# A change to a kernel

A Trainium2 kernel in raw Bass. Each change is traced through the code before it is run; then its result is given, and at the end why.

## The inputs

From the reference program:

~~~python
kernel_name = 'mk_adj_ffn_d2_adj_256_98c791'
~~~

The reference program's inputs, by name, type and shape:

~~~text
x: float32 [64, 256, 256]
adj: float32 [64, 256, 256]
nodemask: float32 [64, 256]
L0_gnn_W: float32 [256, 256]
L0_gnn_b: float32 [256]
L0_ffn_sW1: float32 [256, 256]
L0_ffn_sb1: float32 [256]
L0_ffn_sW2: float32 [256, 128]
L0_ffn_sb2: float32 [128]
L0_ffn_sW3: float32 [128, 256]
L0_ffn_sb3: float32 [256]
L0_ffn_eW1: float32 [4, 256, 128]
L0_ffn_eb1: float32 [4, 128]
L0_ffn_eW2: float32 [4, 128, 64]
L0_ffn_eb2: float32 [4, 64]
L0_ffn_eW3: float32 [4, 64, 256]
L0_ffn_eb3: float32 [4, 256]
L0_ffn_gW: float32 [256, 4]
L0_ffn_gb: float32 [4]
L1_gnn_W: float32 [256, 256]
L1_gnn_b: float32 [256]
L1_ffn_router_w: float32 [8, 256]
L1_ffn_w1: float32 [8, 256, 256]
L1_ffn_b1: float32 [8, 256]
L1_ffn_w2: float32 [8, 256, 256]
L1_ffn_b2: float32 [8, 256]
~~~

## The kernel

This version passes the check below. Parts that the changes do not touch are left out, as marked.

~~~python
from contextlib import ExitStack
import numpy as np
import concourse.bass as bass
from concourse import mybir
fp32 = mybir.dt.float32
f32r = mybir.dt.float32r
bf16 = mybir.dt.bfloat16
i32 = mybir.dt.int32
ALU = mybir.AluOpType
ACT = mybir.ActivationFunctionType
AX = mybir.AxisListType
P = 128
GRAPHS, N, D = 64, 256, 256
TOK = GRAPHS * N
T = 4
PT = T * P
PAIRS = GRAPHS // 2
RING = 4
KD = D // P
E0, E1 = 4, 8
EH1, EH2 = 128, 64
# ... lines 22 to 24 left out
CAP = TOK + P
# ... lines 26 to 30 left out
C_ID, C_TRI, C_SEL, C_MH, C_ML = 0, 128, 256, 512, 513
C_REV8, C_REV4, C_CAP, C_TOK, C_J, C_PAD = 514, 522, 526, 526 + R, 530 + R, 530 + R + NJ
C_POW = C_PAD + ROW
C_ALL = C_POW + PACK
# ... lines 35 to 62 left out
BANK, USE, HI_USE, USES, HI_USES = {}, {}, {}, [0] * 8, [0] * 8
for _j, _b in JOBS:
    USES[_b] += 1
    BANK[_j], USE[_j] = _b, USES[_b]
    if _j in SPLIT:
        HI_USES[_b] += 1
        HI_USE[_j] = HI_USES[_b]
W0 = {}
_at = 0
for _n, _c in [("g0", KD * D), ("g1", KD * D), ("sW1", KD * D), ("eW1", E0 * KD * EH1), ("sW2", KD * P), ("eW2", E0 * P),
               ("sW3", D), ("eW3", 2 * D), ("gW", KD * E0)]:
# ... lines 74 to 81 stand in the diff
    bias_parts = nc.dram_tensor("bias_parts", (2, 2 * E1, D), fp32, kind="Internal").ap()
    ctx = ExitStack()
    with ctx:
        def sem(name):
            return ctx.enter_context(nc.semaphore(name))
        def keep(name, shape, dt=fp32, stack=ctx):
            return stack.enter_context(nc.sbuf_tensor(name, shape, dt))
        cst = keep("cst", [P, C_ALL])
        ones_r = keep("ones_r", [P, PT], f32r)
        id_r = keep("id_r", [P, P], f32r)
        sel_r = keep("sel_r", [P, 2 * P], f32r)
        tri_b = keep("tri_b", [P, P], bf16)
# ... lines 94 to 104 stand in the diff
        minus_half = keep("minus_half", [P, 16])
# ... lines 106 to 112 left out
        idx = [keep(f"idx_{s}", [P, 2, T], i32) for s in range(2)]
# ... lines 114 to 120 stand in the diff
        otmp = keep("otmp", [16, D], fp32, stage_stack)
        mb_stage = keep("mb_stage", [2 * E1, D], fp32, stage_stack)
        mb_hi = keep("mb_hi", [2 * E1, D], f32r, stage_stack)
        mb_lo = keep("mb_lo", [2 * E1, D], f32r, stage_stack)
        stage_stack.close()
        A = ExitStack()
        def ka(name, shape, dt=fp32):
            return keep(name, shape, dt, A)
        xnY = ka("xnY", [P, T, D])
        xThY, xTlY = ka("xThY", [P, KD, PT], f32r), ka("xTlY", [P, KD, PT], f32r)
        ThY, TlY = ka("ThY", [P, T, D], f32r), ka("TlY", [P, T, D], f32r)
        xnB = ka("xnB", [P, T, D])
        xThB, xTlB = ka("xThB", [P, KD, PT], f32r), ka("xTlB", [P, KD, PT], f32r)
# ... lines 134 to 140 left out
        xThA, xTlA = ka("xThA", [P, KD, PT], f32r), ka("xTlA", [P, KD, PT], f32r)
# ... lines 142 to 154 left out
        ch = {n: ka("ch_" + n, [P, 2 * T, E1]) for n in ("lg", "key", "ex", "pr", "r1", "oh1", "r2", "oh2", "msk", "w", "c")}
# ... lines 156 to 165 left out
        def kc(name, shape, dt=fp32):
            return keep(name, shape, dt, C)
        WC = 2 * KD * D
# ... lines 169 to 186 left out
        ps = [ctx.enter_context(nc.psum_tensor(f"bank{b}", [P, 512], fp32)) for b in range(8)]
        bank_full = [sem(f"bank_full{b}") for b in range(8)]
        hi_done = [sem(f"hi_done{b}") for b in range(8)]
# ... lines 190 to 196 stand in the diff
        var_ready = {q: sem("var_ready" + q) for q in "0123"}
        rstd_ready = {q: sem("rstd_ready" + q) for q in "0123"}
        xn_ready = {q: sem("xn_ready" + q) for q in "0123"}
        nb_steps = sem("power_steps")
        scale_ready = sem("scale_ready")
        x1_ready, x3_ready = sem("x1_ready"), sem("x3_ready")
        shift_ready, exp_ready, diff_ready, exp2_ready, cb_ready = (sem(s) for s in ("shift_ready", "exp_ready", "diff_ready", "exp2_ready", "cb_ready"))
        gated, gh_ready = sem("gated"), sem("gh_ready")
        mask_ready, idx_ready = sem("mask_ready"), sem("idx_ready")
        choice_steps, dz_ready = sem("choice_steps"), sem("dz_ready")
        pow_ready = {q: sem("pow_ready" + q) for q in "0123"}
        st_ready, mv_ready = {q: sem("st_ready" + q) for q in "0123"}, {q: sem("mv_ready" + q) for q in "0123"}
        scattered = [sem(f"scattered{s}") for s in range(2)]
        last_scattered = [sem(f"last_scattered{r}") for r in range(2)]
        counts_ready, padded, table_ready = sem("counts_ready"), sem("padded"), sem("table_ready")
# ... lines 212 to 220 left out
        dve_setup, act_steps, a_done, b_steps, mb_steps = (sem(n) for n in ("dve_setup", "act_steps", "a_done", "b_steps", "mb_steps"))
        b1_clear = sem("b1_clear")
        mask_turned, mask_loaded, held = sem("mask_turned"), sem("mask_loaded"), sem("held")
        block = ctx.enter_context(nc.Block())
        def val(n, per, k):
            turn, a_turn, first = n
            return first * per + k if a_turn == 0 else turn * (a_turn * per) + (first * per + k)
# ... lines 228 to 232 left out
            return bass.ds(val(n, per, 0), count)
# ... lines 234 to 239 stand in the diff
            eng.sem_inc(held, 1)
# ... lines 241 to 289 left out
        def _(sp):
            sp.dma_start(cst[:, :], a["consts"]).then_inc(misc, 16)
            sp.dma_start(mask_rows[:, :], a["nodemask"]).then_inc(mask_loaded, 16)
# ... lines 293 to 310 stand in the diff
                rows = rows_of(n, PT, PT)
                sp.dma_start(x[slot(n)][:, :, :], a["x"][rows, :].rearrange("(t p) f -> p t f", p=P)).then_inc(x_loaded[slot(n)], 16)
            def load_adj(n):
# ... lines 314 to 327 stand in the diff
                for h in range(4):
                    experts = mstage[:, h * quarter * WC:(h + 1) * quarter * WC].rearrange("p (e w k n) -> p e w k n", e=quarter, w=2, k=KD)
                    for w, name in enumerate(("w1", "w2")):
                        for e in range(quarter):
                            sp.dma_start(experts[:, e, w, :, :], kp(a[name][h * quarter + e])).then_inc(mw_loaded[h], 16)
            def step(k):
# ... lines 334 to 343 left out
                if starts(k):
                    if active(d):
# ... lines 346 to 351 stand in the diff
                for row in loaded(mybir.EngineType.SP, cnt_i, r * E1, E1, E1 * CAP):
                    sp.dma_start(routed[r][bass.ds(row, P), :], fillers).then_inc(padded, 16)
# ... lines 354 to 358 left out
            sp.wait_ge(mb_kept, 2 * 16)
            sp.wait_ge(b1_clear, 1)
            for i, row in enumerate((0, 1)):
                sp.dma_start(b1r[row:row + 1, :].bitcast(fp32), bias_parts[i].rearrange("(a e) n -> a (e n)", a=1)).then_inc(m_loaded, 16)
            sp.wait_ge(padded, (R + E1) * 16)
# ... lines 364 to 378 left out
        def _(act):
            def freed(job, n, ins):
                ins.then_inc(bank_free[BANK[job]], 1)
            def full(job, n):
                act.wait_ge(bank_full[BANK[job]], val(n, USES[BANK[job]], USE[job]))
# ... lines 384 to 389 stand in the diff
                    t = 2 * gph + i
                    ins = nc.scalar.activation(dst[:, t, :], ps[BANK[job]][:, i * D:(i + 1) * D], ACT.Copy, scale=d[:, t:t + 1])
                ins.then_inc(hi_done[BANK[job]], 1)
            def expert_out(i, n):
                job = f"EP{i}"
                full(job, n)
                nc.scalar.activation(ef[:, i, :], ps[BANK[job]][:, :], ACT.Relu, bias=eb2[:, i:i + 1]).then_inc(bank_free[BANK[job]], 1)
            def conv_out(job, n, dst, gph, d):
# ... lines 398 to 401 left out
                ins.then_inc(bank_free[BANK[job]], 1)
            def norm(n, q, src, dst):
                act.wait_ge(rstd_ready[q], val(n, 1, 1))
                for t in range(T):
                    ins = nc.scalar.activation(dst[:, t, 0:D], src[:, t, :], ACT.Identity, scale=rs[q][:, t:t + 1], bias=rs[q][:, 12 + t:13 + t])
                ins.then_inc(xn_ready[q], 1)
            def degrees(n):
                act.wait_ge(adj_loaded[slot(n, 2)], adj_value(n))
# ... lines 410 to 418 stand in the diff
            def router_in(n, i):
                job = f"xT3k{i}"
                full(job, n)
                nc.scalar.activation(xT3[:, i, :], ps[BANK[job]][:, :], ACT.Copy).then_inc(bank_free[BANK[job]], 1)
            def weights_high(h):
                quarter = E1 // 4
                act.wait_ge(mw_loaded[h], 16 * 2 * quarter)
                cols = slice(h * quarter * WC, (h + 1) * quarter * WC)
                nc.scalar.activation(w1h[:, cols], mstage[:, cols], ACT.Copy).then_inc(mw_hi, 1)
            def step(k):
                a, b, c, d, nxt = k, ago(k, 1), ago(k, 2), ago(k, 3), ago(k, -1)
                A, B, C_, D_ = active(a), active(b), active(c), active(d)
                last = k[1] == 0 and k[2] == STEPS - 1
# ... lines 432 to 437 stand in the diff
                    act.wait_ge(scale_ready, val(a, 1, 1))
# ... lines 439 to 445 stand in the diff
                    high_scaled("T0g1", a, ThA, 1, dsc[slot(a)][:, 0, :])
# ... lines 447 to 458 left out
                if B or D_:
                    act.wait_ge(shift_ready, val(b, 1, 1))
                    nc.scalar.activation(ch["ex"][:, :, :], ch["key"][:, :, :], ACT.Exp).then_inc(exp_ready, 1)
                if last:
                    weights_high(2)
# ... lines 464 to 472 stand in the diff
                    high("S2", b, s2h[:, :], ACT.Relu)
                if B or D_:
                    act.wait_ge(diff_ready, val(b, 1, 1))
                    nc.scalar.activation(ch["pr"][:, 0:T, :], ch["w"][:, 0:T, :], ACT.Exp).then_inc(exp2_ready, 1)
# ... lines 477 to 488 left out
                if B:
                    full("CBT", b)
                    nc.scalar.activation(cbT[0:16, :], ps[BANK["CBT"]][0:16, :], ACT.Copy).then_inc(bank_free[BANK["CBT"]], 1)
# ... lines 492 to 494 left out
                if B:
                    expert_out(1, b)
                    for i in range(2):
                        act.wait_ge(gated, val(b, 2, i + 1))
                        nc.scalar.activation(gh[:, i, :], ps[BANK[f"G{i}"]][:, :], ACT.Copy).then_inc(gh_ready, 1)
# ... lines 500 to 505 stand in the diff
                if C_:
                    act.wait_ge(scattered[slot(c, 2)], scatter_value(c))
                    norm(c, "3", x[slot(c)], pay[slot(c, 2)])
            rows = bass.ds(0, PT)
# ... lines 510 to 535 stand in the diff
                act.wait_ge(rows_full, n + 1)
                nc.scalar.activation(gTh[v][:, :], ps[v][:, :], ACT.Copy).then_inc(gT_hi, 1)
            def gelu(t, u, later):
                n, v = unit_of(t, u, later), (u + later) % V2
                act.wait_ge(hid_full, n + 1)
                nc.scalar.activation(hf[v][:, :], ps[2 + v][:, :], ACT.Gelu).then_inc(hf_ready, 1)
            def hidden_high(t, u, later):
                n, v = unit_of(t, u, later), (u + later) % V2
                act.wait_ge(hidT_full, n + 1)
                nc.scalar.activation(hTh[v][:, :], ps[4 + v][:, :], ACT.Copy).then_inc(hT_hi, 1)
            def weighted(t, u, r):
                n, v, q = unit_of(t, u), u % V2, u % U
                act.wait_ge(out_full, n + 1)
                for i in range(UT):
                    half = ps[6 + v][:, i * D:(i + 1) * D]
# ... lines 551 to 571 left out
        def _(dve):
            V = nc.vector
            def low(job, n, dst, hi, op=None):
                dve.wait_ge(hi_done[BANK[job]], val(n, HI_USES[BANK[job]], HI_USE[job]))
                bank = ps[BANK[job]]
                if op is None:
                    ins = V.tensor_tensor(dst, bank[:, :], hi, ALU.subtract)
# ... lines 579 to 584 stand in the diff
                    t = 2 * gph + i
                    ins = V.scalar_tensor_tensor(out=dst[:, t, :], in0=ps[BANK[job]][:, i * D:(i + 1) * D], scalar=d[:, t:t + 1],
                                                 in1=hi[:, t, :].bitcast(fp32), op0=ALU.mult, op1=ALU.subtract)
                ins.then_inc(bank_free[BANK[job]], 1)
# ... lines 589 to 614 left out
            def choices(b, d, B, D_):
                k = [0]
                def after(ins):
                    k[0] += 1
                    ins.then_inc(choice_steps, 1)
# ... lines 620 to 622 left out
                b8 = lambda ap: ap.unsqueeze(2).to_broadcast([P, 2 * T, E1])
                F = slice(None)
                if B:
# ... lines 626 to 632 stand in the diff
                else:
                    V.sem_inc(choice_steps, 1)
                    k[0] += 1
                if D_:
                    job = "RL"
                    dve.wait_ge(bank_full[BANK[job]], val(d, USES[BANK[job]], USE[job]))
                    V.tensor_copy(ch["lg"][:, T:2 * T, :], ps[BANK[job]][:, 0:T * E1].rearrange("p (t e) -> p t e", t=T))\
                        .then_inc(bank_free[BANK[job]], 1)
                    dve.wait_ge(bank_free[BANK[job]], val(d, USES[BANK[job]], USE[job] + 1))
# ... lines 642 to 707 left out
                if D_:
# ... lines 709 to 726 left out
                    V.tensor_tensor(base[:, :], ps[BANK[job]][:, T * R:(T + 1) * R], base[:, :], ALU.add).then_inc(bank_free[BANK[job]], 1)
# ... lines 728 to 735 left out
                else:
# ... lines 737 to 745 stand in the diff
                    low(f"ATg{q}", n, flat(ATl, q), flat(ATh, q).bitcast(fp32))
            def weights_low(h):
                quarter = E1 * WC // 4
                dve.wait_ge(mw_hi, h + 1)
                cols = slice(h * quarter, (h + 1) * quarter)
                V.tensor_tensor(w1l[:, cols], mstage[:, cols], w1h[:, cols].bitcast(fp32), ALU.subtract).then_inc(mw_ready, 1)
            def step(k):
# ... lines 753 to 762 left out
                if A:
# ... lines 764 to 770 stand in the diff
                    low_scaled("T0g1", a, TlA, ThA, 1, dsc[slot(a)][:, 0, :])
                if B:
                    for m in range(2):
                        low(f"S1m{m}", b, hl[:, m, :], hh[:, m, :].bitcast(fp32), ALU.max)
                go()
                go()
# ... lines 777 to 783 stand in the diff
                        low(f"E1e{i}", b, hl[:, 2 + i, :], hh[:, 2 + i, :].bitcast(fp32), ALU.max)
# ... lines 785 to 796 left out
                for i in range(2):
                    if B:
                        low(f"E1e{2 + i}", b, hl[:, i, :], hh[:, i, :].bitcast(fp32), ALU.max)
                    go()
# ... lines 801 to 806 stand in the diff
                if starts(k):
                    scales(nxt)
                if B:
                    for i in range(2):
                        job = f"G{i}"
                        dve.wait_ge(bank_full[BANK[job]], val(b, USES[BANK[job]], USE[job]))
                        dve.wait_ge(bank_free[BANK[f"EP{i}"]], val(b, USES[BANK[f"EP{i}"]], USE[f"EP{i}"] + 1))
                        V.tensor_tensor(ps[BANK[job]][:, :], ps[BANK[job]][:, :], ef[:, i, :], ALU.mult).then_inc(gated, 1)
                    for i in range(2):
                        job = f"G{i}"
                        dve.wait_ge(gh_ready, val(b, 2, i + 1))
                        V.tensor_tensor(gl[:, i, :], ps[BANK[job]][:, :], gh[:, i, :].bitcast(fp32), ALU.subtract).then_inc(bank_free[BANK[job]], 1)
# ... lines 819 to 825 left out
                if B:
                    for q in range(2):
                        job = f"O1g{q}"
                        dve.wait_ge(bank_full[BANK[job]], val(b, USES[BANK[job]], USE[job]))
                        half = x[slot(b)][:, 2 * q:2 * q + 2, :].rearrange("p a b -> p (a b)")
                        V.tensor_tensor(half, half, ps[BANK[job]][:, :], ALU.add).then_inc(bank_free[BANK[job]], 1)
                    for q in range(2):
                        dve.wait_ge(bank_free[BANK[f"O1g{q}"]], val(b, USES[BANK[f"O1g{q}"]], USE[f"O1g{q}"] + 1))
            c0, n = W0["eW2"]
            V.memset(stage[:, c0:c0 + n], 0.0).then_inc(w_ready, 1)
            V.memset(bstage[:, :], 0.0)
            V.memset(ostage[:, :], 0.0).then_inc(w_ready, 1)
            V.memset(minus_half[:, :], -0.5)
            V.memset(ch["lg"][:, :, :], KEY_FLOOR)
            V.memset(ch["pr"][:, :, :], 0.0)
            V.memset(cbT[:, :].bitcast(fp32), 0.0)
# ... lines 842 to 847 stand in the diff
            V.memset(ones_r[:, :].bitcast(fp32), 1.0).then_inc(dve_setup, 1)
            dve.wait_ge(dve_setup, 2)
            dve.wait_ge(misc, 16)
# ... lines 851 to 856 left out
            V.tensor_copy(mask_cols[:, :], ps[0][:, 0:P]).then_inc(dve_setup, 1)
            dve.wait_ge(dve_setup, 3)
            for b in range(8):
                V.sem_inc(bank_free[b], 1)
            first = (None, 0, 0)
            dve.wait_ge(x_loaded[0], 16)
# ... lines 863 to 891 stand in the diff
            def b_step(ins):
# ... lines 893 to 937 left out
            def finish(t, u, r):
# ... lines 939 to 943 left out
                if r == 0:
                    for i in range(UT):
                        ins = V.scalar_tensor_tensor(out=ysb[q][:, i, :], in0=g[q][:, i, 0:D], scalar=g[q][:, i, D + 3:D + 4],
# ... lines 947 to 966 left out
        def _(pool):
# ... lines 968 to 979 left out
            def residual(n, name, add, ready):
                for q in range(2):
                    job = f"{name}g{q}"
                    pool.wait_ge(bank_free[BANK[job]], val(n, USES[BANK[job]], USE[job] + 1))
                    half = lambda b: b[:, 2 * q:2 * q + 2, :].rearrange("p a b -> p (a b)")
# ... lines 985 to 1037 left out
        def _(pe):
            mm, turn = nc.tensor.matmul, nc.tensor.transpose
# ... lines 1040 to 1046 left out
            def mm3(o, left, right, start, stop):
                mm(o, left[0], right[0], start=start, stop=False)
                mm(o, left[0], right[1], start=False, stop=False)
                return mm(o, left[1], right[0], start=False, stop=stop)
            def W(name, lo, cols):
                return w0(0, name, lo, cols), w0(1, name, lo, cols)
            def transposes(n, name, src, blocks=range(KD)):
                for k in blocks:
                    job = f"{name}k{k}"
                    free(job, n)
# ... lines 1057 to 1063 stand in the diff
                    job = f"{name}g{q}"
                    free(job, n)
# ... lines 1066 to 1075 stand in the diff
                    job = f"{name}g{q}"
                    free(job, n)
                    for i in range(2):
                        o = ps[BANK[job]][:, i * D:(i + 1) * D]
                        for jb in range(2):
                            cols = slice(i * P, (i + 1) * P)
# ... lines 1082 to 1087 left out
            def dense(n, job, weights, rights, bias):
                free(job, n)
                o = ps[BANK[job]][:, :]
                if bias is not None:
                    mm(o, brow[:, bias:bias + P], ones_r[:, :], start=True, stop=False)
                for k, (w, x_) in enumerate(zip(weights, rights)):
                    ins = mm3(o, w, x_, bias is None and k == 0, k == len(weights) - 1)
# ... lines 1095 to 1101 stand in the diff
                dense(n, f"EP{i}", [W("eW2", (2 * i + e) * P, P) for e in range(2)], [H[(2 * (i + 1) + e) % 4] for e in range(2)], None)
            H = [(hh[:, m, :], hl[:, m, :]) for m in range(4)]
# ... lines 1104 to 1106 left out
            def lead_adj(n):
                pe.wait_ge(adj_loaded[slot(n, 2)], adj_value(n))
                for q in range(2):
                    job = f"ATg{q}"
                    free(job, n)
                    for jb in range(2):
# ... lines 1113 to 1126 stand in the diff
                if D_:
# ... lines 1128 to 1134 stand in the diff
                    for i in range(KD):
                        read_out(f"xT1k{i}", b)
                    job = "GL"
                    free(job, b)
                    for t in range(T):
                        o = ps[BANK[job]][:, t * 2 * E0:(t + 1) * 2 * E0]
                        for i in range(KD):
                            cols = slice(t * P, (t + 1) * P)
                            mm(o, xThB[:, i, cols], gWp[:, i, :], start=(i == 0), stop=False)
                            ins = mm(o[:, 0:E0], xTlB[:, i, cols], gWp[:, i, 0:E0], start=False, stop=(i == KD - 1))
# ... lines 1145 to 1151 stand in the diff
                    for t in range(T):
                        for i in range(KD):
                            ins = mm(ps[BANK[job]][:, t * E1:(t + 1) * E1], xT3[:, i, t * P:(t + 1) * P], rW[:, i, :], start=(i == 0), stop=(i == KD - 1))
# ... lines 1155 to 1157 left out
                if C_:
                    pe.wait_ge(xn_ready["2"], val(c, 1, 1))
                    transposes(c, "xT2", xnY)
# ... lines 1161 to 1169 stand in the diff
                    experts_in(b, 3)
# ... lines 1171 to 1203 left out
                if B:
                    for i in range(2):
                        if i == 1 and starts(k):
                            lead_adj(nxt)
                        parts = [(q, ps[BANK[f"O1g{q}"]][:, i * D:(i + 1) * D], slice((2 * q + i) * P, (2 * q + i + 1) * P)) for q in range(2)]
# ... lines 1209 to 1213 left out
                        for e in range(2):
                            if i == 0:
                                read_out(f"G{e}", b)
                            for q, o, cols in parts:
                                ins = mm3(o, (gh[:, e, cols], gl[:, e, cols]), W("eW3", e * D, D), False, e == 1)
                                if e == 1 and i == 1:
                                    filled(f"O1g{q}", ins)
# ... lines 1221 to 1227 stand in the diff
                for i in range(UT):
# ... lines 1229 to 1231 left out
                ins.then_inc(full, 1)
# ... lines 1233 to 1238 left out
            def product(bank, w, h, l, experts, full, between=None):
                kept = None
                for i, e in enumerate(experts):
# ... lines 1242 to 1245 left out
                    for k in range(KD):
                        cols = slice((i * KD + k) * P, (i * KD + k + 1) * P)
# ... lines 1248 to 1314 left out
~~~

## The check

Each version is built for the chip and then run in the instruction-level simulator with its race detector on. The run must end, and the outputs must be finite and agree with the reference within bounds. A version can fail by a data race, a semaphore race, a deadlock, NaN or inf, wrong values, a read of memory that it has not written, or a refusal by the build. The simulator fills memory that was never written with NaN and refuses most reads of bytes that still belong to an earlier tile.

## Change 1, to the kernel above

~~~diff
--- before.py
+++ after.py
@@ -74,8 +74,10 @@
     W0[_n] = (_at, _c)
     _at += _c
 W0_COLS = _at
-B0 = {"g0": 0, "g1": D, "sb1": 2 * D, "eb1": 3 * D, "sb2": 3 * D + E0 * EH1}
-B0_COLS = 3 * D + E0 * EH1 + P
+B0 = {"g0": 0, "g1": D, "sb1": 2 * D, "gb": 3 * D, "eb1": 3 * D + E0, "sb2": 3 * D + E0 + E0 * EH1}
+FOLDED = B0["sb2"]
+B0_COLS = FOLDED + P
+LIFT = 1.0
 LOW_ROW = 32
 def build(nc, a, out):
     routed = [nc.dram_tensor(f"routed{r}", (E1 * CAP + E1 * P, ROW), fp32, kind="Internal").ap() for r in range(2)]
@@ -94,11 +96,10 @@
         ones_b = keep("ones_b", [P, P], bf16)
         w0h = keep("w0h", [P, W0_COLS], f32r)
         w0l = keep("w0l", [P, W0_COLS], f32r)
-        brow = keep("brow", [P, B0_COLS], f32r)
+        brow = keep("brow", [P, P], f32r)
         o_bias = keep("o_bias", [P, D], f32r)
         eb2 = keep("eb2", [P, 2])
         rW = keep("rW", [P, KD, E1])
-        gb = keep("gb", [P, E0])
         gWp = keep("gWp", [P, KD, 2 * E0], f32r)
         base = keep("base", [P, R])
         tok = keep("tok", [P, T])
@@ -114,7 +115,8 @@
         stage_stack = ExitStack()
         stage = keep("stage", [P, W0_COLS], fp32, stage_stack)
         bstage = keep("bstage", [P, B0_COLS], fp32, stage_stack)
-        btmp = keep("btmp", [P, B0_COLS], f32r, stage_stack)
+        btmp = keep("btmp", [P, P], f32r, stage_stack)
+        minus_ones = keep("minus_ones", [P, P], fp32, stage_stack)
         ostage = keep("ostage", [16, D], fp32, stage_stack)
         ohi = keep("ohi", [16, D], f32r, stage_stack)
         olo = keep("olo", [16, D], f32r, stage_stack)
@@ -190,7 +192,9 @@
         bank_free = [sem(f"bank_free{b}") for b in range(8)]
         w_loaded, w_hi, w_ready = sem("w_loaded"), sem("w_hi"), sem("w_ready")
         mb_kept = sem("mb_kept")
-        bias_loaded, o_copied = sem("bias_loaded"), sem("o_copied")
+        bias_loaded, rows_in = sem("bias_loaded"), sem("bias_rows_in")
+        fold_in = [sem(f"fold_in{i}") for i in range(3)]
+        fold_sum, folded = sem("fold_sum"), sem("folded")
         misc = sem("setup_steps")
         x_loaded, adj_loaded = [sem(f"x_loaded{s}") for s in range(RING)], [sem(f"adj_loaded{s}") for s in range(2)]
         deg_ready = sem("deg_ready")
@@ -234,6 +238,23 @@
         def w0(half, name, lo, cols):
             c0, _ = W0[name]
             return (w0h, w0l)[half][:, c0 + lo:c0 + lo + cols]
+        W0_SPLIT = (0, KD * D, W0["sW2"][0] - E0 * KD * EH1, W0["sW2"][0], W0_COLS)
+        part = lambda name: stage[:, W0[name][0]:W0[name][0] + W0[name][1]]
+        by_k = lambda name: part(name).rearrange("p (k n) -> p k n", k=KD)
+        by_expert = part("eW1").rearrange("p (e k n) -> p e k n", e=E0, k=KD)
+        bias_row = lambda name, n: bstage[:, B0[name]:B0[name] + n]
+        def fold_places(i):
+            return ([("g0", ps[4][:, 0:D])], [("g1", ps[5][:, 0:D]), ("sW1", ps[5][:, D:2 * D]), ("gW", ps[7][:, 0:E0])], [("eW1", ps[6][:, :])])[i]
+        BIAS_OF = {"g0": ("g0", D), "g1": ("g1", D), "sW1": ("sb1", D), "gW": ("gb", E0), "eW1": ("eb1", E0 * EH1)}
+        def fold_products(i):
+            for name, o in fold_places(i):
+                yield o, bias_row(*BIAS_OF[name]), [by_expert[:, :, k, :] if name == "eW1" else by_k(name)[:, k, :] for k in range(KD)]
+        def fold_views(i):
+            for name, o in fold_places(i):
+                if name == "eW1":
+                    yield by_expert, o.rearrange("p (e n) -> p e n", e=E0).unsqueeze(2).to_broadcast([P, E0, KD, EH1])
+                else:
+                    yield by_k(name), o.unsqueeze(1).to_broadcast([P, KD, BIAS_OF[name][1]])
         def b3(ap, n):
             return ap.unsqueeze(2).to_broadcast([P, T, n])
         def hold(eng):
@@ -293,18 +314,18 @@
             col = lambda name: stage[:, W0[name][0]:W0[name][0] + W0[name][1]]
             kp = lambda ap: ap.rearrange("(k p) n -> p k n", p=P)
             k2 = lambda ap, k: ap.rearrange("p (k n) -> p k n", k=k)
-            sp.dma_start(k2(col("g0"), KD), kp(a["g0W"])).then_inc(w_loaded, 16)
-            sp.dma_start(k2(col("g1"), KD), kp(a["g1W"])).then_inc(w_loaded, 16)
-            sp.dma_start(k2(col("sW1"), KD), kp(a["sW1"])).then_inc(w_loaded, 16)
+            sp.dma_start(k2(col("g0"), KD), kp(a["g0W"])).then_inc(fold_in[0], 16)
+            sp.dma_start(k2(col("g1"), KD), kp(a["g1W"])).then_inc(fold_in[1], 16)
+            sp.dma_start(k2(col("sW1"), KD), kp(a["sW1"])).then_inc(fold_in[1], 16)
+            sp.dma_start(k2(col("gW"), KD), kp(a["gW"])).then_inc(fold_in[1], 16)
+            for e in range(E0):
+                sp.dma_start(k2(col("eW1")[:, e * D:(e + 1) * D], KD), kp(a["eW1"][e])).then_inc(fold_in[2], 16)
             sp.dma_start(k2(col("sW2"), KD), kp(a["sW2"])).then_inc(w_loaded, 16)
             sp.dma_start(col("sW3"), a["sW3"]).then_inc(w_loaded, 16)
             sp.dma_start(k2(col("eW3"), 2), a["eW3"].rearrange("(b e) g o -> (e g) b o", b=2)).then_inc(w_loaded, 16)
-            sp.dma_start(k2(col("gW"), KD), kp(a["gW"])).then_inc(w_loaded, 16)
+            sp.wait_ge(w_ready, 1)
             for e in range(E0):
-                sp.dma_start(k2(col("eW1")[:, e * D:(e + 1) * D], KD), kp(a["eW1"][e])).then_inc(w_loaded, 16)
                 c0 = e * P + (e % 2) * EH2
-                if e == 0:
-                    sp.wait_ge(w_ready, 1)
                 sp.dma_start(col("eW2")[:, c0:c0 + EH2], a["eW2"][e]).then_inc(w_loaded, 16)
             sp.dma_start(rW[:, :, :], kp(a["rW"])).then_inc(w_loaded, 16)
             def load(n):
@@ -314,14 +335,15 @@
                 rows = rows_of(n, PT, PT)
                 sp.dma_start(adj[slot(n, 2)][:, :, :], a["adj"][rows, :].rearrange("(t p) f -> p t f", p=P)).then_inc(adj_loaded[slot(n, 2)], 16)
             fillers = cst[:, C_PAD:C_PAD + ROW]
-            sp.wait_ge(w_loaded, 16 * 16)
-            sp.wait_ge(misc, 16)
-            for r in range(2):
-                for e in range(E1):
-                    sp.dma_start(routed[r][E1 * CAP + e * P:E1 * CAP + (e + 1) * P, :], fillers).then_inc(padded, 16)
-            sp.wait_ge(mb_steps, 1)
-            for i, part in enumerate((mb_hi, mb_lo)):
-                sp.dma_start(bias_parts[i], part[:, :].bitcast(fp32)).then_inc(mb_kept, 16)
+            def spare_rows():
+                sp.wait_ge(misc, 16)
+                for r in range(2):
+                    for e in range(E1):
+                        sp.dma_start(routed[r][E1 * CAP + e * P:E1 * CAP + (e + 1) * P, :], fillers).then_inc(padded, 16)
+            def keep_biases():
+                sp.wait_ge(mb_steps, 1)
+                for i, part in enumerate((mb_hi, mb_lo)):
+                    sp.dma_start(bias_parts[i], part[:, :].bitcast(fp32)).then_inc(mb_kept, 16)
             def load_experts():
                 last, quarter = (None, 0, PAIRS - 1), E1 // 4
                 sp.wait_ge(bank_free[BANK["M1g1"]], val(last, USES[BANK["M1g1"]], USE["M1g1"] + 1))
@@ -346,6 +368,10 @@
                         sp.wait_ge(xn_ready["3"], val(d, 1, 1))
                         hold(sp)
                     load(nxt)
+                if k[1] == 0 and k[2] == 0:
+                    keep_biases()
+                if k[1] == 0 and k[2] == 1:
+                    spare_rows()
             over_steps(sp, step)
             sp.wait_ge(counts_ready, 1)
             def fill_up(r):
@@ -384,6 +410,9 @@
             def high(job, n, dst, func=ACT.Copy):
                 full(job, n)
                 nc.scalar.activation(dst, ps[BANK[job]][:, :], func).then_inc(hi_done[BANK[job]], 1)
+            def high_lifted(job, n, dst):
+                full(job, n)
+                nc.scalar.activation(dst, ps[BANK[job]][:, :], ACT.Copy, bias=LIFT).then_inc(hi_done[BANK[job]], 1)
             def high_scaled(job, n, dst, gph, d):
                 full(job, n)
                 for i in range(2):
@@ -410,9 +439,16 @@
                 for t in range(T):
                     ins = nc.scalar.activation(junk[:, t, :], adj[slot(n, 2)][:, t, :], ACT.Copy, accum_out=deg[:, t:t + 1])
                 ins.then_inc(deg_ready, 1)
+            def split_high(i):
+                lo, hi = W0_SPLIT[i:i + 2]
+                if i < 3:
+                    act.wait_ge(folded, i + 1)
+                else:
+                    act.wait_ge(w_loaded, 8 * 16)
+                nc.scalar.activation(w0h[:, lo:hi], stage[:, lo:hi], ACT.Copy).then_inc(w_hi, 1)
             def lead_rows(n):
                 for i in range(KD):
-                    high(f"xT0k{i}", n, xThA[:, i, :])
+                    high_lifted(f"xT0k{i}", n, xThA[:, i, :])
             def lead_adj(n):
                 for q in range(2):
                     high(f"ATg{q}", n, ATh[slot(n)][:, q, :, :].rearrange("p a b -> p (a b)"))
@@ -432,6 +468,7 @@
                 if k[1] == 0 and k[2] == 0:
                     act.wait_ge(x_loaded[0], 16)
                     norm(a, "0", x[0], xnA)
+                    split_high(0)
                     lead_rows(a)
                     lead_adj(a)
                 if A:
@@ -439,7 +476,7 @@
                     high_scaled("T0g0", a, ThA, 0, dsc[slot(a)][:, 0, :])
                 if B:
                     for i in range(KD):
-                        high(f"xT1k{i}", b, xThB[:, i, :])
+                        high_lifted(f"xT1k{i}", b, xThB[:, i, :])
                 if D_:
                     router_in(d, 0)
                 if A:
@@ -464,9 +501,12 @@
                 if A:
                     for q in range(2):
                         conv_out(f"M0g{q}", a, xnA, q, dsc[slot(a)][:, 0, :])
+                    if k[1] == 0 and k[2] == 0:
+                        for i in range(1, 4):
+                            split_high(i)
                 if C_:
                     for i in range(KD):
-                        high(f"xT2k{i}", c, xThY[:, i, :])
+                        high_lifted(f"xT2k{i}", c, xThY[:, i, :])
                 if B:
                     for i in range(2):
                         high(f"E1e{i}", b, hh[:, 2 + i, :], ACT.Relu)
@@ -500,6 +540,9 @@
                 if starts(k):
                     lead_rows(nxt)
                 if A:
+                    if k[1] == 0 and k[2] == 0:
+                        act.wait_ge(w_ready, 7)
+                        act.wait_ge(mb_kept, 2 * 16)
                     norm(a, "1", x[slot(a)], xnB)
                 if starts(k):
                     lead_adj(nxt)
@@ -510,26 +553,21 @@
             act.dma_start(adj[0][:, :, :], a["adj"][rows, :].rearrange("(t p) f -> p t f", p=P)).then_inc(adj_loaded[0], 16)
             act.dma_start(x[0][:, :, :], a["x"][rows, :].rearrange("(t p) f -> p t f", p=P)).then_inc(x_loaded[0], 16)
             act.wait_ge(w_ready, 2)
+            row_of = lambda src: (src if len(src.shape) == 1 else src.rearrange("e n -> (e n)")).rearrange("(a n) -> a n", a=1)
+            for name, src in (("g0", a["g0b"]), ("g1", a["g1b"]), ("sb1", a["sb1"]), ("gb", a["gb"]), ("eb1", a["eb1"])):
+                flat = row_of(src)
+                act.dma_start(bstage[0:1, B0[name]:B0[name] + flat.shape[1]], flat).then_inc(rows_in, 16)
             for row in (0, LOW_ROW):
-                for name, src in (("g0", a["g0b"]), ("g1", a["g1b"]), ("sb1", a["sb1"]), ("eb1", a["eb1"]), ("sb2", a["sb2"])):
-                    flat = src if len(src.shape) == 1 else src.rearrange("e n -> (e n)")
-                    n = flat.shape[0]
-                    act.dma_start(bstage[row:row + 1, B0[name]:B0[name] + n], flat.rearrange("(a n) -> a n", a=1)).then_inc(bias_loaded, 16)
+                act.dma_start(bstage[row:row + 1, FOLDED:FOLDED + P], row_of(a["sb2"])).then_inc(bias_loaded, 16)
             for r0 in (0, 4, 8):
                 act.dma_start(ostage[r0:r0 + 4, :], a["eb3"]).then_inc(bias_loaded, 16)
             for r0 in (12, 13):
                 act.dma_start(ostage[r0:r0 + 1, :], a["sb3"].rearrange("(a n) -> a n", a=1)).then_inc(bias_loaded, 16)
             for b in range(2):
                 act.dma_start(eb2[:, b:b + 1], a["eb2"].rearrange("e (g a) -> (e g) a", a=1)[b * P:(b + 1) * P, :]).then_inc(bias_loaded, 16)
-            act.dma_start(gb[:, :], a["gb"].rearrange("(a n) -> a n", a=1).to_broadcast([P, E0])).then_inc(bias_loaded, 16)
             for w, name in enumerate(("b1", "b2")):
                 act.dma_start(mb_stage[w * E1:(w + 1) * E1, :], a[name]).then_inc(bias_loaded, 16)
             degrees((None, 0, 0))
-            act.wait_ge(w_loaded, 16 * 16)
-            for i in range(4):
-                cols = slice(i * W0_COLS // 4, (i + 1) * W0_COLS // 4)
-                nc.scalar.activation(w0h[:, cols], stage[:, cols], ACT.Copy).then_inc(w_hi, 1)
-            act.wait_ge(mb_kept, 2 * 16)
             over_steps(act, step)
             def rows_high(t, u, later):
                 n, v = unit_of(t, u, later), (u + later) % V2
@@ -579,6 +617,10 @@
                 else:
                     ins = V.scalar_tensor_tensor(out=dst, in0=bank[:, :], scalar=0.0, in1=hi, op0=op, op1=ALU.subtract)
                 ins.then_inc(bank_free[BANK[job]], 1)
+            def low_lifted(job, n, dst, hi):
+                dve.wait_ge(hi_done[BANK[job]], val(n, HI_USES[BANK[job]], HI_USE[job]))
+                V.scalar_tensor_tensor(out=dst, in0=ps[BANK[job]][:, :], scalar=LIFT, in1=hi, op0=ALU.add, op1=ALU.subtract)\
+                    .then_inc(bank_free[BANK[job]], 1)
             def low_scaled(job, n, dst, hi, gph, d):
                 dve.wait_ge(hi_done[BANK[job]], val(n, HI_USES[BANK[job]], HI_USE[job]))
                 for i in range(2):
@@ -626,7 +668,7 @@
                     job = "GL"
                     dve.wait_ge(bank_full[BANK[job]], val(b, USES[BANK[job]], USE[job]))
                     gates = ps[BANK[job]][:, 0:T * 2 * E0].rearrange("p (t e) -> p t e", t=T)
-                    after(V.tensor_tensor(ch["lg"][:, 0:T, 0:E0], gates[:, :, 0:E0], gb[:, :].unsqueeze(1).to_broadcast([P, T, E0]), ALU.add))
+                    after(V.tensor_copy(ch["lg"][:, 0:T, 0:E0], gates[:, :, 0:E0]))
                     settle()
                     V.tensor_tensor(ch["lg"][:, 0:T, 0:E0], ch["lg"][:, 0:T, 0:E0], gates[:, :, E0:2 * E0], ALU.add).then_inc(bank_free[BANK[job]], 1)
                     dve.wait_ge(bank_free[BANK[job]], val(b, USES[BANK[job]], USE[job] + 1))
@@ -737,9 +779,41 @@
                     V.sem_inc(choice_steps, 14)
                     k[0] += 14
                 assert k[0] == CHOICE_STEPS, k[0]
+            def fold(i):
+                dve.wait_ge(fold_sum, i + 1)
+                for ins in [V.scalar_tensor_tensor(out=w, in0=sums, scalar=1.0 / (LIFT * D), in1=w, op0=ALU.mult, op1=ALU.add)
+                            for w, sums in fold_views(i)]:
+                    pass
+                ins.then_inc(folded, 1)
+            def split_low(i):
+                lo, hi = W0_SPLIT[i:i + 2]
+                dve.wait_ge(w_hi, i + 1)
+                V.tensor_tensor(w0l[:, lo:hi], stage[:, lo:hi], w0h[:, lo:hi].bitcast(fp32), ALU.subtract).then_inc(w_ready, 1)
+            def other_biases():
+                dve.wait_ge(bias_loaded, 16 * 9)
+                V.tensor_copy(brow[:, :], bstage[:, FOLDED:FOLDED + P]).then_inc(dve_setup, 1)
+                V.tensor_copy(ohi[:, :], ostage[:, :])
+                V.tensor_copy(mb_hi[:, :], mb_stage[:, :]).then_inc(dve_setup, 1)
+                dve.wait_ge(dve_setup, 5)
+                V.tensor_tensor(mb_lo[:, :], mb_stage[:, :], mb_hi[:, :].bitcast(fp32), ALU.subtract).then_inc(mb_steps, 1)
+                V.tensor_copy(btmp[LOW_ROW:LOW_ROW + 1, :], brow[LOW_ROW:LOW_ROW + 1, :].bitcast(fp32)).then_inc(dve_setup, 1)
+                V.tensor_tensor(olo[:, :], ostage[:, :], ohi[:, :].bitcast(fp32), ALU.subtract).then_inc(dve_setup, 1)
+                dve.wait_ge(dve_setup, 7)
+                V.tensor_tensor(brow[LOW_ROW:LOW_ROW + 1, :], bstage[LOW_ROW:LOW_ROW + 1, FOLDED:FOLDED + P], btmp[LOW_ROW:LOW_ROW + 1, :].bitcast(fp32),
+                                ALU.subtract)
+                V.tensor_scalar(otmp[:, :], ohi[:, :].bitcast(fp32), cst[0:16, C_MH:C_MH + 1], None, ALU.mult)
+                V.memset(o_bias[:, :].bitcast(fp32), 0.0).then_inc(dve_setup, 1)
+                dve.wait_ge(dve_setup, 8)
+                V.scalar_tensor_tensor(out=o_bias[0:16, :], in0=olo[:, :].bitcast(fp32), scalar=cst[0:16, C_ML:C_ML + 1], in1=otmp[:, :],
+                                       op0=ALU.mult, op1=ALU.add)
+            def gate_weights():
+                dve.wait_ge(w_ready, 6)
+                for half in range(2):
+                    ins = V.tensor_copy(gWp[:, :, half * E0:(half + 1) * E0], w0(half, "gW", 0, KD * E0).bitcast(fp32).rearrange("p (k e) -> p k e", k=KD))
+                ins.then_inc(w_ready, 1)
             def lead_rows(n):
                 for i in range(KD):
-                    low(f"xT0k{i}", n, xTlA[:, i, :], xThA[:, i, :].bitcast(fp32))
+                    low_lifted(f"xT0k{i}", n, xTlA[:, i, :], xThA[:, i, :].bitcast(fp32))
             def lead_adj(n):
                 flat = lambda t, q: t[slot(n)][:, q, :, :].rearrange("p a b -> p (a b)")
                 for q in range(2):
@@ -764,7 +838,7 @@
                     low_scaled("T0g0", a, TlA, ThA, 0, dsc[slot(a)][:, 0, :])
                 if B:
                     for i in range(KD):
-                        low(f"xT1k{i}", b, xTlB[:, i, :], xThB[:, i, :].bitcast(fp32))
+                        low_lifted(f"xT1k{i}", b, xTlB[:, i, :], xThB[:, i, :].bitcast(fp32))
                 if C_:
                     stats(c, "2", x[slot(c)])
                 if A:
@@ -777,7 +851,7 @@
                 go()
                 for i in range(KD):
                     if C_:
-                        low(f"xT2k{i}", c, xTlY[:, i, :], xThY[:, i, :].bitcast(fp32))
+                        low_lifted(f"xT2k{i}", c, xTlY[:, i, :], xThY[:, i, :].bitcast(fp32))
                     go()
                 for i in range(2):
                     if B:
@@ -801,6 +875,13 @@
                 go()
                 for _ in chain:
                     pass
+                if k[1] == 0 and k[2] == 0:
+                    for i in range(1, 3):
+                        fold(i)
+                    other_biases()
+                    for i in range(1, 4):
+                        split_low(i)
+                    gate_weights()
                 if A:
                     dve.wait_ge(x1_ready, val(a, 2, 2))
                     stats(a, "1", x[slot(a)])
@@ -842,6 +923,7 @@
             V.memset(ones_b[:, :], 1.0)
             V.memset(cb[:, :, :].bitcast(fp32), 0.0)
             V.memset(btmp[:, :].bitcast(fp32), 0.0)
+            V.memset(minus_ones[:, :], -1.0)
             V.memset(otmp[:, :], 1.0).then_inc(dve_setup, 1)
             dve.wait_ge(dve_setup, 1)
             V.memset(cb[:, :, 12:14].bitcast(fp32), 1.0)
@@ -863,29 +945,8 @@
             stats(first, "0", x[0])
             degree_factors(first)
             scales(first)
-            dve.wait_ge(bias_loaded, 16 * 20)
-            V.tensor_copy(brow[:, :], bstage[:, :]).then_inc(dve_setup, 1)
-            V.tensor_copy(ohi[:, :], ostage[:, :])
-            V.tensor_copy(mb_hi[:, :], mb_stage[:, :]).then_inc(dve_setup, 1)
-            dve.wait_ge(dve_setup, 5)
-            V.tensor_tensor(mb_lo[:, :], mb_stage[:, :], mb_hi[:, :].bitcast(fp32), ALU.subtract).then_inc(mb_steps, 1)
-            V.tensor_copy(btmp[LOW_ROW:LOW_ROW + 1, :], brow[LOW_ROW:LOW_ROW + 1, :].bitcast(fp32)).then_inc(dve_setup, 1)
-            V.tensor_tensor(olo[:, :], ostage[:, :], ohi[:, :].bitcast(fp32), ALU.subtract).then_inc(dve_setup, 1)
-            dve.wait_ge(dve_setup, 7)
-            V.tensor_tensor(brow[LOW_ROW:LOW_ROW + 1, :], bstage[LOW_ROW:LOW_ROW + 1, :], btmp[LOW_ROW:LOW_ROW + 1, :].bitcast(fp32), ALU.subtract)
-            V.tensor_scalar(otmp[:, :], ohi[:, :].bitcast(fp32), cst[0:16, C_MH:C_MH + 1], None, ALU.mult)
-            V.memset(o_bias[:, :].bitcast(fp32), 0.0).then_inc(dve_setup, 1)
-            dve.wait_ge(dve_setup, 8)
-            V.scalar_tensor_tensor(out=o_bias[0:16, :], in0=olo[:, :].bitcast(fp32), scalar=cst[0:16, C_ML:C_ML + 1], in1=otmp[:, :],
-                                   op0=ALU.mult, op1=ALU.add)
-            for i in range(4):
-                dve.wait_ge(w_hi, i + 1)
-                cols = slice(i * W0_COLS // 4, (i + 1) * W0_COLS // 4)
-                V.tensor_tensor(w0l[:, cols], stage[:, cols], w0h[:, cols].bitcast(fp32), ALU.subtract).then_inc(w_ready, 1)
-            dve.wait_ge(w_ready, 6)
-            for half in range(2):
-                ins = V.tensor_copy(gWp[:, :, half * E0:(half + 1) * E0], w0(half, "gW", 0, KD * E0).bitcast(fp32).rearrange("p (k e) -> p k e", k=KD))
-            ins.then_inc(w_ready, 1)
+            fold(0)
+            split_low(0)
             over_steps(dve, step)
             dve.wait_ge(idx_ready, PAIRS)
             k = [0]
@@ -1057,7 +1118,7 @@
                     for t in range(T):
                         ins = turn(ps[BANK[job]][:, t * P:(t + 1) * P], src[:, t, k * P:(k + 1) * P], ident)
                     filled(job, ins)
-            def linear(n, name, xt, h, l, w, bias, graphs=range(2)):
+            def linear(n, name, xt, h, l, w, graphs=range(2)):
                 if 0 in graphs:
                     read_out(f"{xt}k1", n)
                 for q in graphs:
@@ -1066,10 +1127,9 @@
                     for i in range(2):
                         t = 2 * q + i
                         o = ps[BANK[job]][:, i * D:(i + 1) * D]
-                        mm(o, ones_r[:, 0:P], brow[:, B0[bias]:B0[bias] + D], start=True, stop=False)
                         for k in range(KD):
                             cols = slice(t * P, (t + 1) * P)
-                            ins = mm3(o, (h[:, k, cols], l[:, k, cols]), W(w, k * D, D), False, k == KD - 1)
+                            ins = mm3(o, (h[:, k, cols], l[:, k, cols]), W(w, k * D, D), k == 0, k == KD - 1)
                     filled(job, ins)
             def conv(n, s, name, h, l, loops, graphs=range(2)):
                 for q in graphs:
@@ -1095,7 +1155,7 @@
                 filled(job, ins)
             def experts_in(n, i):
                 e_blocks = [W("eW1", i * D + k * EH1, EH1) for k in range(KD)]
-                dense(n, f"E1e{i}", e_blocks, [(xThB[:, k, :], xTlB[:, k, :]) for k in range(KD)], B0["eb1"] + i * EH1)
+                dense(n, f"E1e{i}", e_blocks, [(xThB[:, k, :], xTlB[:, k, :]) for k in range(KD)], None)
             def experts_mid(n, i):
                 for e in range(2):
                     read_out(f"E1e{2 * i + e}", n)
@@ -1113,14 +1173,25 @@
                         for i in range(2):
                             ins = turn(ps[BANK[job]][:, jb * N + i * P:jb * N + (i + 1) * P], adj[slot(n, 2)][:, 2 * q + i, jb * P:(jb + 1) * P], ident)
                     filled(job, ins)
+            def column_sums(i):
+                pe.wait_ge(fold_in[i], 16 * (1, 3, 4)[i])
+                sums = fold_products(i)
+                for o, bias, parts in sums:
+                    mm(o, ones_r[:, 0:P].bitcast(fp32), bias, start=True, stop=False)
+                    for k, part in enumerate(parts):
+                        ins = mm(o, minus_ones[:, :], part, start=False, stop=k == KD - 1)
+                ins.then_inc(fold_sum, 1)
             def step(k):
                 a, b, c, d, nxt = k, ago(k, 1), ago(k, 2), ago(k, 3), ago(k, -1)
                 A, B, C_, D_ = active(a), active(b), active(c), active(d)
                 if k[1] == 0 and k[2] == 0:
                     lead_rows(a)
                     lead_adj(a)
+                    pe.wait_ge(w_ready, 3)
+                if k[1] == 0 and k[2] == 1:
+                    pe.wait_ge(w_ready, 7)
                 if A:
-                    linear(a, "T0", "xT0", xThA, xTlA, "g0", "g0", (0,))
+                    linear(a, "T0", "xT0", xThA, xTlA, "g0", (0,))
                 if B:
                     pe.wait_ge(xn_ready["1"], val(b, 1, 1))
                     transposes(b, "xT1", xnB)
@@ -1128,7 +1199,10 @@
                     pe.wait_ge(xn_ready["3"], val(d, 1, 1))
                     transposes(d, "xT3", pay[slot(d, 2)], (0,))
                 if A:
-                    linear(a, "T0", "xT0", xThA, xTlA, "g0", "g0", (1,))
+                    linear(a, "T0", "xT0", xThA, xTlA, "g0", (1,))
+                if k[1] == 0 and k[2] == 0:
+                    column_sums(1)
+                    column_sums(2)
                 if D_:
                     transposes(d, "xT3", pay[slot(d, 2)], (1,))
                 if B:
@@ -1145,7 +1219,7 @@
                     filled(job, ins)
                     xT = [(xThB[:, i, :], xTlB[:, i, :]) for i in range(KD)]
                     for m in range(2):
-                        dense(b, f"S1m{m}", [W("sW1", i * D + m * P, P) for i in range(KD)], xT, B0["sb1"] + m * P)
+                        dense(b, f"S1m{m}", [W("sW1", i * D + m * P, P) for i in range(KD)], xT, None)
                 if D_:
                     job = "RL"
                     free(job, d)
@@ -1161,9 +1235,9 @@
                 if B:
                     experts_in(b, 0)
                     experts_in(b, 1)
-                    dense(b, "S2", [W("sW2", i * P, P) for i in range(KD)], H[0:2], B0["sb2"])
+                    dense(b, "S2", [W("sW2", i * P, P) for i in range(KD)], H[0:2], 0)
                 if C_:
-                    linear(c, "T1", "xT2", xThY, xTlY, "g1", "g1")
+                    linear(c, "T1", "xT2", xThY, xTlY, "g1")
                 if B:
                     experts_in(b, 2)
                     experts_mid(b, 0)
@@ -1221,7 +1295,9 @@
             pe.wait_ge(misc, 16)
             pe.wait_ge(mask_loaded, 16)
             turn(ps[0][:, 0:P], mask_rows[:, :], ident).then_inc(mask_turned, 1)
-            pe.wait_ge(w_ready, 7)
+            pe.wait_ge(rows_in, 5 * 16)
+            pe.wait_ge(dve_setup, 2)
+            column_sums(0)
             over_steps(pe, step)
             pe.wait_ge(table_ready, 1)
             def turned(bank, src, full):
~~~

### Trace

1. Inventory, in diff order.
- `B0` gains `gb`; `FOLDED`, `LIFT` are new. `brow` and `btmp` shrink to 128 columns, `gb` goes, and `minus_ones` joins the stage stack.
- New semaphores: `rows_in`, `fold_in[0..2]`, `fold_sum`, `folded`. New helpers name banks 4 to 7.
- SP: g0, g1, sW1, gW and eW1 loads move to `fold_in`. `spare_rows` moves to step 1 and `keep_biases` to step 0.
- ACT: `high_lifted` for xT0/xT1/xT2. `split_high` moves into step 0. Bias rows go once to `rows_in`, the rest to `bias_loaded`. New waits precede norm "1".
- DVE: `low_lifted`, `fold`, `split_low`, `other_biases`, `gate_weights`. The gate bias add becomes a copy.
- PE: `column_sums`. Bias matmuls vanish from `linear`, experts and sW1; S2 uses offset 0. The waits become 3 and 7.

2. Arithmetic. bstage is zero except row 0 in the folded columns, so ones times bstage gives b on all 128 output partitions. `minus_ones` gives -colsum(W). Each weight gains c = (b - colsum)/256. Lifted rows give the sum over k of (x+1)(W+c) = xW + c·sum(x) + colsum + 256c. The rows come from a normalisation with scale and bias from `rs`, so sum(x) is near 0 and the result is xW + b. xT3 stays on `router_in` without a lift, and its weights rW are not folded. The algebra holds.

3. Split of the lifted rows. ACT writes `Copy` with bias 1.0 to f32r; DVE writes (bank + 1.0) - hi. Both use one PSUM input, and the other DVE operand is SBUF. The fold is also legal: one PSUM operand, one SBUF operand and an SBUF output. Broadcast steps stay inside dim 1 and later.

4. Column shapes. g0 is [P,2,256] against sums [P,256] unsqueezed to [P,2,256]. eW1 is [P,4,2,128] against [P,4,128] spread over k. The moving operand `by_expert[:, :, k, :]` has 4·128 = 512 columns, one bank. In bank 5, g1 finishes before sW1 starts, so the second `start=True` clears bits but no data of the finished group.

5. Split ranges. W0 offsets: g0 0, g1 512, sW1 1024, eW1 1536, sW2 2560, gW 4096, total 4104. `W0_SPLIT` = (0, 512, 2560-1024 = 1536, 2560, 4104). Part 0 is g0; part 1 is g1 and sW1; part 2 is eW1; part 3 holds the rest with gW. gW is folded by `fold(1)`, and ACT reaches part 3 after waiting `folded` 3 for part 2. Covered.

6. Counts on the weights. fold_in: 1, 3 and 4 DMAs against `16 * (1, 3, 4)[i]`. rows_in: five DMAs against `5 * 16`. w_loaded: sW2, sW3, eW3 (3), eW2 (4), rW (1) = 8 against `8 * 16`. w_ready: two memsets, split 0 makes 3, splits 1 to 3 make 6, gate makes 7. PE waits 3 at step 0 and 7 at step 1. All agree.

7. Counts on `bias_loaded`, whose wait changed from `16 * 20` to `16 * 9`. Old: 2·5 rows + 3 + 2 + 2 + 1 (gb) + 2 (b1, b2) = 20, exact. New: sb2 into rows 0 and 32 is 2; eb3 at 0, 4, 8 makes 5; sb3 at 12, 13 makes 7; `eb2` for two b makes 9; `mb_stage` for b1 and b2 makes 11. The total is 176, yet the line reads `dve.wait_ge(bias_loaded, 16 * 9)`, which is 144.

8. Is anything else ordering those last two DMAs? The next DVE readers are `V.tensor_copy(brow...)`, `V.tensor_copy(ohi...)` and `V.tensor_copy(mb_hi[:, :], mb_stage[:, :])`. The other waits on DVE's printed path are fold_sum, w_hi, hi_done, x_loaded[0], misc and dve_setup; none carries b1/b2 completion. ACT issued them, but the Trainium skill's DMA engine page says completion is not FIFO per issuing engine, and that two DMAs in flight on one semaphore can fill each other's count. So 144 can be reached by b1 and b2 standing in for two eb3 loads, or by partial sums from all eleven. The wait has no fixed set of increments, and the reads of `bstage`, `ostage` and `mb_stage` are unordered with some DMA writes. The partial groups fold_in and mw_loaded have their own semaphores; this one does not.

9. Stage aliasing. Bytes, roughly: stage 0–16416, bstage to 22064, btmp to 22576, minus_ones to 23088, ostage, ohi, olo to 26160, otmp to 27184, mb_stage, mb_hi, mb_lo to 30256. In A: xnB 20480–24576, xThB to 28672, xTlB to 32768. xnA and xThA lie beyond 32768, as the order of declarations shows, so step 0 may write them. Norm "1" writes xnB after `w_ready` 7 and `mb_kept` 32, closing weights, minus_ones and mb parts. The Y buffers belong to C, active two steps later.

10. Deadlock in step 0. ACT blocks at `split_high(1)` on `folded` 2, before `lead_rows(nxt)`. Does DVE need `lead_rows(nxt)` before `fold(1)`? ACT's G copies, which wait `gated`, precede its `lead_rows(nxt)`; so in a full step DVE's `low` for those rows has to follow the printed `gated` lines, which are after the fold. PE issues `column_sums(1)` after T0, needing only DMAs. At the start, DVE's `fold(0)` needs PE's `column_sums(0)`, which waits `dve_setup` 2, `rows_in` and fold_in. `split_low(0)` needs ACT's norm, whose statistics DVE made already. No cycle is visible; SP's hidden lines before `load(nxt)` cannot be judged.

11. Banks 4 to 7 in the fold. `column_sums` takes no `free`, and lead jobs follow it at once on PE. Whether a job reuses bank 4 before `fold(0)` reads it, or 5 to 7 before `fold(1)` and `fold(2)`, rests on `JOBS`, which is left out. Open, with no weight of its own.

12. Weighing. The printed certain fault is 144 against 176 on `bias_loaded`. The wait is met first, before the reads behind it, and eleven unordered DMAs can meet it in different combinations. That points to a semaphore race, with a data race on `mb_stage` as the nearest alternative naming. Values would probably be right in simulated time, since the loads are long done by then. The forecast is a semaphore race at the `16 * 9` wait.

Verdict before the run: it fails with a semaphore race (chance of passing: 8 in 100).

### Result

The version was refused by the build.

~~~text
AssertionError: scalar_tensor_tensor: in0 lowers to [[512, 128], [128, 4], [0, 2], [1, 128]], which has 3 free dimensions of more than one element; the compiler back end takes at most two besides the partition dimension (contiguous dimensions merge: slice or rearrange the operand so that they do, or issue one scalar_tensor_tensor per outer index) (the compiler back end: "ScalarTensorTensor instruction requires 2D or 3D inputs")
  line 950, in _: over_steps(dve, step)
  line 269, in over_steps: step((None, 0, k))
  line 880, in step: fold(i)
  line 784, in fold: for ins in [V.scalar_tensor_tensor(out=w, in0=sums, scalar=1.0 / (LIFT * D), in1=w, op0=ALU.mult, op1=ALU.add)
~~~

## Why change 1 failed

Another version passed the same check. Against the failing version:

~~~diff
--- before.py
+++ after.py
@@ -252,7 +252,8 @@
         def fold_views(i):
             for name, o in fold_places(i):
                 if name == "eW1":
-                    yield by_expert, o.rearrange("p (e n) -> p e n", e=E0).unsqueeze(2).to_broadcast([P, E0, KD, EH1])
+                    for k in range(KD):
+                        yield by_expert[:, :, k, :], o.rearrange("p (e n) -> p e n", e=E0)
                 else:
                     yield by_k(name), o.unsqueeze(1).to_broadcast([P, KD, BIAS_OF[name][1]])
         def b3(ap, n):
@@ -790,7 +791,7 @@
                 dve.wait_ge(w_hi, i + 1)
                 V.tensor_tensor(w0l[:, lo:hi], stage[:, lo:hi], w0h[:, lo:hi].bitcast(fp32), ALU.subtract).then_inc(w_ready, 1)
             def other_biases():
-                dve.wait_ge(bias_loaded, 16 * 9)
+                dve.wait_ge(bias_loaded, 16 * 11)
                 V.tensor_copy(brow[:, :], bstage[:, FOLDED:FOLDED + P]).then_inc(dve_setup, 1)
                 V.tensor_copy(ohi[:, :], ostage[:, :])
                 V.tensor_copy(mb_hi[:, :], mb_stage[:, :]).then_inc(dve_setup, 1)
~~~

`fold_views` yields, for `eW1`, `o.rearrange("p (e n) -> p e n", e=E0).unsqueeze(2).to_broadcast([P, E0, KD, EH1])`, and `fold` passes it as `in0` of `V.scalar_tensor_tensor`. Its free dimensions are [128, 4], [0, 2], [1, 128]. Without the middle one, step 128 with count 4 over a run of 128 would merge into 512 contiguous elements. The zero step between them prevents that, so three dimensions larger than one remain.

The rule comes from the message: at most two free dimensions besides the partition dimension. `fold(0)` and `fold(1)` are within it, since `o.unsqueeze(1)` gives [0, 2], [1, n]. `eW1` is in `fold(2)`, so the build stops there, likely in the `i = 2` trip of `for i in range(1, 3)`.

The repair loops over `k` and yields `by_expert[:, :, k, :]` with the plain sums. The weight view is then [256, 4], [1, 128] and the sums merge to one run. Each weight still gets the same addend once, so this cures the fault and does not merely silence the check. `fold` still attaches `then_inc(folded, 1)` to the last instruction only.

On a chip. The build refuses this version, so no program exists and nothing reaches a chip.

The trace in hindsight. Step 3 went wrong. It called the fold legal because "Broadcast steps stay inside dim 1 and later", which tests where the broadcast sits, not how many dimensions survive merging. Step 4 wrote down `eW1` as [P,4,2,128] against sums "spread over k" and checked only that the shapes match. Lowering `.unsqueeze(2).to_broadcast([P, E0, KD, EH1])` by hand gives steps 128, 0, 1, which cannot merge.

Steps 7 and 8 counted correctly: eleven DMAs, 176, against `16 * 9`. The passing version has `16 * 11`, so that second fault is gone from it. No run shows it failing (not run), because the build stopped earlier. Step 12 forecast this simulator fault and did not weigh a build refusal, which precedes any run. Its remark that values would probably be right was also not run.

Step 9 placed `xnA` beyond 32768 by declaration order, but its declaration is not printed.

To carry over. When a change feeds a broadcast view to `scalar_tensor_tensor`, write each operand as step and count pairs, merge what is contiguous, and count the free dimensions left. A zero step inserted between two otherwise contiguous dimensions keeps them apart.
